# A change to a kernel

A Trainium2 kernel in raw Bass. Each change is traced through the code before it is run; then its result is given, and at the end why.

## The reference

~~~python
import numpy as np
import jax
import jax.numpy as jnp
def _softmax(x, axis=-1):
    return jax.nn.softmax(x, axis=axis)
def _gelu(x):
    return jax.nn.gelu(x, approximate=True)
def _silu(x):
    return jax.nn.silu(x)
def _sigmoid(x):
    return jax.nn.sigmoid(x)
def _layernorm(x, axis=-1, eps=1e-05):
    m = jnp.mean(x, axis=axis, keepdims=True)
    v = jnp.var(x, axis=axis, keepdims=True)
    return (x - m) / jnp.sqrt(v + eps)
def _scatter_add(tgt, idx, src, axis=0):
    return tgt.at[idx].add(src)
def _segment_sum(src, seg, n):
    return jax.ops.segment_sum(src, seg, n)
kernel_name = 'mk_seq_postln_d1_jaxref_r4_94fb8f'
def setup_inputs(seed: int=0):
    np.random.seed(seed)
    _w = jnp.asarray
    def _L0_attn_setup():
        import math
        import jax, jax.numpy as jnp
        import numpy as np
        N_EMBD = 256
        N_HEAD = 16
        NUM_BUCKETS = 32
        MAX_DISTANCE = 128
        def _relative_position_bucket(relative_position, num_buckets=NUM_BUCKETS, max_distance=MAX_DISTANCE):
            rp = -jnp.minimum(relative_position, 0)
            max_exact = num_buckets // 2
            is_small = rp < max_exact
            rp_large = max_exact + (jnp.log(rp.astype(jnp.float32) / max_exact + 1e-10) / math.log(max_distance / max_exact) * (num_buckets - max_exact)).astype(jnp.int32)
            rp_large = jnp.minimum(rp_large, num_buckets - 1)
            return jnp.where(is_small, rp, rp_large)
        key = jax.random.key(seed)
        ks = jax.random.split(key, 6)
        B, T, C = (4, 512, N_EMBD)
        s_in = 1.0 / math.sqrt(C)
        x = jax.random.normal(ks[0], (B, T, C), dtype=jnp.float32)
        W_attn = jax.random.normal(ks[1], (3 * C, C), dtype=jnp.float32) * s_in
        b_attn = jnp.zeros((3 * C,), dtype=jnp.float32)
        W_proj = jax.random.normal(ks[2], (C, C), dtype=jnp.float32) * s_in
        b_proj = jnp.zeros((C,), dtype=jnp.float32)
        rel_emb = jax.random.normal(ks[3], (NUM_BUCKETS, N_HEAD), dtype=jnp.float32) * 0.02
        return {'x': x, 'W_attn': W_attn, 'b_attn': b_attn, 'W_proj': W_proj, 'b_proj': b_proj, 'rel_emb': rel_emb}
    _L0_attn_in = _L0_attn_setup()
    def _L0_ffn_setup():
        import jax, jax.numpy as jnp
        import numpy as np
        D_MODEL = 256
        HIDDEN = 1024
        N_ROUTING = 2
        key = jax.random.key(seed)
        ks = jax.random.split(key, 10)
        s = 0.02
        x = jax.random.normal(ks[0], (4, 1024, D_MODEL), dtype=jnp.float32)
        gate_w = jax.random.normal(ks[1], (N_ROUTING, D_MODEL), dtype=jnp.float32) * s
        w1 = jax.random.normal(ks[2], (N_ROUTING, D_MODEL, HIDDEN), dtype=jnp.float32) * s
        b1 = jax.random.normal(ks[3], (N_ROUTING, HIDDEN), dtype=jnp.float32) * s
        w2 = jax.random.normal(ks[4], (N_ROUTING, HIDDEN, D_MODEL), dtype=jnp.float32) * s
        b2 = jax.random.normal(ks[5], (N_ROUTING, D_MODEL), dtype=jnp.float32) * s
        sw1 = jax.random.normal(ks[6], (D_MODEL, HIDDEN), dtype=jnp.float32) * s
        sb1 = jax.random.normal(ks[7], (HIDDEN,), dtype=jnp.float32) * s
        sw2 = jax.random.normal(ks[8], (HIDDEN, D_MODEL), dtype=jnp.float32) * s
        sb2 = jax.random.normal(ks[9], (D_MODEL,), dtype=jnp.float32) * s
        return {'x': x, 'gate_w': gate_w, 'w1': w1, 'b1': b1, 'w2': w2, 'b2': b2, 'sw1': sw1, 'sb1': sb1, 'sw2': sw2, 'sb2': sb2}
    _L0_ffn_in = _L0_ffn_setup()
    _d = {'L0_attn_x': _L0_attn_in['x'], 'L0_attn_W_attn': _L0_attn_in['W_attn'], 'L0_attn_b_attn': _L0_attn_in['b_attn'], 'L0_attn_W_proj': _L0_attn_in['W_proj'], 'L0_attn_b_proj': _L0_attn_in['b_proj'], 'L0_attn_rel_emb': _L0_attn_in['rel_emb'], 'L0_ffn_gate_w': _L0_ffn_in['gate_w'], 'L0_ffn_w1': _L0_ffn_in['w1'], 'L0_ffn_b1': _L0_ffn_in['b1'], 'L0_ffn_w2': _L0_ffn_in['w2'], 'L0_ffn_b2': _L0_ffn_in['b2'], 'L0_ffn_sw1': _L0_ffn_in['sw1'], 'L0_ffn_sb1': _L0_ffn_in['sb1'], 'L0_ffn_sw2': _L0_ffn_in['sw2'], 'L0_ffn_sb2': _L0_ffn_in['sb2']}
    _x0 = _d['L0_attn_x']
    _d['L0_attn_x'] = jax.random.normal(jax.random.fold_in(jax.random.key(seed), 1), (4, 1024, 256), dtype=_x0.dtype)
    del _x0
    return _d
def reference(L0_attn_x, L0_attn_W_attn, L0_attn_b_attn, L0_attn_W_proj, L0_attn_b_proj, L0_attn_rel_emb, L0_ffn_gate_w, L0_ffn_w1, L0_ffn_b1, L0_ffn_w2, L0_ffn_b2, L0_ffn_sw1, L0_ffn_sb1, L0_ffn_sw2, L0_ffn_sb2):
    def _L0_attn_ref(x, W_attn, b_attn, W_proj, b_proj, rel_emb):
        import math
        import jax, jax.numpy as jnp
        import numpy as np
        N_EMBD = 256
        N_HEAD = 16
        NUM_BUCKETS = 32
        MAX_DISTANCE = 128
        def _relative_position_bucket(relative_position, num_buckets=NUM_BUCKETS, max_distance=MAX_DISTANCE):
            rp = -jnp.minimum(relative_position, 0)
            max_exact = num_buckets // 2
            is_small = rp < max_exact
            rp_large = max_exact + (jnp.log(rp.astype(jnp.float32) / max_exact + 1e-10) / math.log(max_distance / max_exact) * (num_buckets - max_exact)).astype(jnp.int32)
            rp_large = jnp.minimum(rp_large, num_buckets - 1)
            return jnp.where(is_small, rp, rp_large)
        B, T, C = x.shape
        H = N_HEAD
        D = C // H
        qkv = x @ W_attn.T + b_attn
        q, k, v = jnp.split(qkv, 3, axis=-1)
        q = q.reshape(B, T, H, D).transpose(0, 2, 1, 3)
        k = k.reshape(B, T, H, D).transpose(0, 2, 1, 3)
        v = v.reshape(B, T, H, D).transpose(0, 2, 1, 3)
        pos = jnp.arange(T)
        rel_pos = pos[None, :] - pos[:, None]
        buckets = _relative_position_bucket(rel_pos)
        rel_bias = rel_emb[buckets]
        rel_bias = rel_bias.transpose(2, 0, 1)[None]
        att = jnp.einsum('bhqd,bhkd->bhqk', q, k) * (1.0 / math.sqrt(D))
        att = att + rel_bias
        causal = jnp.tril(jnp.ones((T, T), dtype=bool))
        att = jnp.where(causal[None, None], att, -jnp.inf)
        att = jax.nn.softmax(att, axis=-1)
        y = jnp.einsum('bhqk,bhkd->bhqd', att, v)
        y = y.transpose(0, 2, 1, 3).reshape(B, T, C)
        y = y @ W_proj.T + b_proj
        return y
    def _L0_ffn_ref(x, gate_w, w1, b1, w2, b2, sw1, sb1, sw2, sb2):
        import jax, jax.numpy as jnp
        import numpy as np
        D_MODEL = 256
        HIDDEN = 1024
        N_ROUTING = 2
        B, S, D = x.shape
        xf = x.reshape(-1, D)
        gate_scores = xf @ gate_w.T
        gate_probs = jax.nn.softmax(gate_scores, axis=-1)
        top1 = jnp.argmax(gate_probs, axis=-1)
        one_hot = jax.nn.one_hot(top1, N_ROUTING, dtype=xf.dtype)
        masked = xf[None, :, :] * one_hot.T[:, :, None]
        h = jax.nn.relu(jnp.einsum('end,edh->enh', masked, w1) + b1[:, None, :])
        expert_out = jnp.einsum('enh,ehd->end', h, w2) + b2[:, None, :]
        routing_output = expert_out.sum(axis=0)
        shared = jax.nn.relu(xf @ sw1 + sb1) @ sw2 + sb2
        return (routing_output + shared).reshape(B, S, D)
    x = L0_attn_x
    x = _layernorm(x + _L0_attn_ref(x, L0_attn_W_attn, L0_attn_b_attn, L0_attn_W_proj, L0_attn_b_proj, L0_attn_rel_emb), axis=-1)
    x = _layernorm(x + _L0_ffn_ref(x, L0_ffn_gate_w, L0_ffn_w1, L0_ffn_b1, L0_ffn_w2, L0_ffn_b2, L0_ffn_sw1, L0_ffn_sb1, L0_ffn_sw2, L0_ffn_sb2), axis=-1)
    return x
_drawn_inputs = setup_inputs
def setup_inputs(seed=0):
    import zlib
    import numpy as np
    out = dict(_drawn_inputs(seed))
    spreads = {'L0_attn_b_attn': (0.0, 0.1), 'L0_attn_b_proj': (0.0, 0.1)}
    factors = {'L0_attn_rel_emb': 25.859, 'L0_ffn_b1': 5.17, 'L0_ffn_sb1': 6.774, 'L0_ffn_sb2': 2.81}
    for name, (base, spread) in spreads.items():
        noise = np.random.default_rng([zlib.crc32(name.encode()), seed]).standard_normal(out[name].shape)
        drawn = base * np.exp(spread * noise) if base else spread * noise
        out[name] = jnp.asarray(drawn.astype(out[name].dtype))
    for name, factor in factors.items():
        out[name] = (out[name] * factor).astype(out[name].dtype)
    return out
~~~

## The kernel

This version passes the check below. Parts that the changes do not touch are left out, as marked.

~~~python
from contextlib import ExitStack
import numpy as np
import concourse.bass as bass
from concourse import mybir
F32 = mybir.dt.float32
F32R = mybir.dt.float32r
I32 = mybir.dt.int32
BF16 = mybir.dt.bfloat16
ALU = mybir.AluOpType
ACT = mybir.ActivationFunctionType
AX = mybir.AxisListType
P = 128
B, T, C = 4, 1024, 256
H, D = 16, 16
HID = 1024
E = 2
KC = C // P
TT = 512
NB = TT // P
TILES = B * T // TT
TPB = T // TT
HC = HID // P
UH = 4
UNITS = H // UH
KB = T // P
BUCKETS = 32
WIN = 2 * P
NPART = 2
STACK = 3 * D
GUARD = 2
KROWS = STACK + GUARD
ROWS_H = 64
EPS = 1e-5
ROW = C + 8
SLOTS_D = B * T + TT
EXP_TILES = TILES + 1
MASKED = -1.0e30
EXP_TOP = 72.0
EXP_BOTTOM = 65.0
NORM_SLACK = 1.015
SELF_SLACK = 0.01
# ... lines 42 to 50 stand in the diff
def output_pieces():
    summed, out = set(), []
    for s, blocks in enumerate(STEPS):
        pieces = []
        for half, j, q, w, col in blocks:
            at = q
            while at < q + w:
                end = at + P
                while end < q + w and ((half, end) in summed) == ((half, at) in summed):
                    end += P
                last = s + 1 == HALF_END[half] and (half, j) == [x[:2] for x in blocks if x[0] == half][-1] and end == q + w
                fresh = at == q and not any(x[0] == half for x in summed)
                pieces.append((half, j, at, end - at, col + at - q, fresh, last))
                at = end
            summed |= {(half, x) for x in range(q, q + w, P)}
        out.append(pieces)
    return out
PIECES = output_pieces()
PAIRS = UH // 2
SLOTS = 3
PBUFS = 6
ST_DMAS = 10
SKEW = 16
AP_UNITS = 2
def near(step):
    out = []
    for half, j, q, w, col in step:
        first = TT * half + q - P * j
        if first < WIN:
            out.append((col, min(w, WIN - first), first))
    return out
NEAR_STEPS = [s for s in range(NSTEP) if near(STEPS[s])]
def bucket_rows():
# ... lines 84 to 89 left out
    rows = np.zeros((BUCKETS, 3 * P), np.float32)
    rows[bucket, np.arange(3 * P)] += 1
    rows[BUCKETS - 1] -= 1
    return rows
def build(nc, x, w_attn, b_attn, w_proj, b_proj, rel_emb, gate_w, w1, b1, w2, b2, sw1, sb1, sw2, sb2,
          buckets, out):
    with ExitStack() as ctx:
# ... lines 97 to 110 left out
        slots = ctx.enter_context(nc.psum_tensor("slots", [P, SLOTS, 2, TT], F32))
        o_ps = ctx.enter_context(nc.psum_tensor("o_ps", [P, 2, TT], F32))
        xs_d = dram("xs_d", [SLOTS_D, ROW], F32)
        base_d = dram("base_d", [SLOTS_D, C], F32)
        pad_row = sb("pad_row", [P, ROW])
        TILE_BYTES = NB * ROW * 4
# ... lines 117 to 127 left out
        with ExitStack() as held:
# ... lines 129 to 138 left out
            first = project_in(nc, ctx, ready, slots, o_ps, ident, wp_hi, wp_lo, bp_row, v_all, shared_at, y_at, bias_t, wide, neg_guard, guard_fill, qk_d, guard_d, pad_row, rs_at,
                               k_st, v_st, q_first, st_ld, x_tiles, w_attn, b_attn, w_proj, b_proj, rel_emb, buckets)
            exact = exact_maxima(nc, ctx, ready, slots, o_ps, ident, bias_t, wide, qk_d, guard_d, q_first, st_ld, shared_at)
            heads = attend(nc, ctx, ready, slots, o_ps, v_all, bias_t, neg_guard, y_t, qk_d, guard_d, k_st, v_st,
                           [q_first, q_second], st_ld, shared_at, shared_w, shared_raw, sw1, sw2, tile, divide, rs_row,
                           xs_d, base_d, pad_row)
        ffn = feed_forward(nc, ctx, ready, slots, o_ps, ident, shared_w, shared_raw, shared_at, y_at, xs_d, base_d, pad_row,
# ... lines 146 to 177 left out
class Ready:
    def __init__(self, nc, keep):
# ... lines 180 to 188 left out
        self.pads = sem("pads_ready")
# ... lines 190 to 193 left out
def load_parts(sp, q_rows, k_rows, first, k_st, q_st, loaded):
    for side in range(2):
        at = ROWS_H * side
        heads = slice(first + side, first + side + UH - 1, 2)
# ... lines 198 to 201 left out
def unit_rows(qk_d, b, g):
    rows = qk_d.rearrange("b c n (d h) t -> b c (n d) h t", d=D)
    q_rows = rows[bass.ds(b, 1), g // 2].rearrange("o r h t -> (o r) h t")
    k_rows = rows[bass.ds(b, 1), KC + g // 2].rearrange("o r h t -> (o r) h t")
    return q_rows, k_rows, UH * (g % 2)
def load_guard(sp, guard_d, b, g, q_st, loaded):
    rows = guard_d[bass.ds(b, 1)].rearrange("o g h t -> (o g) h t")
    for side in range(2):
        at = ROWS_H * side + STACK
        heads = slice(UH * g + side, UH * g + side + UH - 1, 2)
        sp.dma_start(q_st[at:at + GUARD].bitcast(F32), rows[:, heads]).then_inc(loaded, 16)
# ... lines 213 to 228 left out
def project_in(nc, keep, ready, slots, o_ps, ident, wp_hi, wp_lo, bp_row, v_all, shared_at, y_at, bias_t, wide, neg_guard, guard_fill, qk_d, guard_d, pad_row, rs_at,
               k_st, v_st, q_first, st_ld, x_tiles, w_attn, b_attn, w_proj, b_proj, rel_emb, buckets):
    HG = H // KC
    with ExitStack() as ctx:
# ... lines 233 to 245 left out
        xt = [sb("xt_hi", [P, TPB, KC, TT], F32R), overlay(nc, "xt_lo", [P, TPB, KC, TT], F32R, rs_at)]
        NC = 2 * KC
        parts = overlay(nc, "parts", [P, 2, NC, NPART, TT], F32R, y_at)
        member = sb("member", [P, 32], BF16)
        squares = overlay(nc, "squares", [P, NC, TT], BF16, shared_at + 3 * quarter)
        selfs = overlay(nc, "selfs", [P, KC, TT], BF16, shared_at + 3 * quarter + NC * TT * 2)
# ... lines 252 to 254 left out
        tops = sb("tops", [1, 16])
# ... lines 256 to 284 left out
        def sync(sp):
# ... lines 286 to 299 left out
            def spread_bias():
                sp.wait_ge(dist_sb, 1)
                sp.dma_start(bias_rows.rearrange("p h x -> h p x"),
                             by_dist[:, :].unsqueeze(1).to_broadcast([H, SKEW, 3 * P])).then_inc(dist_out, 16)
# ... lines 304 to 308 left out
            def body(b, before, after):
                for t in range(TPB):
                    n = TPB * b + t
                    if after:
# ... lines 313 to 315 left out
                    if not before and t == 0:
                        spread_bias()
                    for c in range(NC):
                        dst = qk_d[bass.ds(b, 1), c, :, :, TT * t:TT * t + TT].rearrange("o n p t -> p (o n) t")
                        sp.wait_ge(low_ok, NC * n + c + 1)
                        sp.dma_start(dst, parts[:, t, c].bitcast(F32)).then_inc(stored[t], 16)
# ... lines 322 to 333 left out
            for part in range(GUARD):
# ... lines 335 to 337 left out
                sp.dma_start(guard_d[1:B, part].rearrange("b h t -> b (h t)").rearrange("b (p n) -> p b n", p=P),
                             src.unsqueeze(1).to_broadcast([P, B - 1, P])).then_inc(ready.guard_rows, 16)
        def gpsimd(pool):
# ... lines 341 to 350 left out
            pool.memset(pad_row[:, 0:C], 0.0).then_inc(ready.ones, 1)
            pool.memset(pad_row[:, C:ROW], float(B * T)).then_inc(ready.ones, 1)
            def body(b, before, after):
# ... lines 354 to 363 left out
            pool.wait_ge(bias_in, 16 * P // SKEW)
            pool.affine_select(out=bias_t[:, :, :], in_=bias_t[:, :, :], compare_op=ALU.is_ge, fill=MASKED,
                               base=0, pattern=[[0, H], [1, WIN]], channel_multiplier=-1).then_inc(bias_ok, 1)
            body(B - 1, True, False)
        def scalar(act):
            def high_x(n, t, waits):
                act.wait_ge(xt_ps, n + 1)
                if waits:
                    act.wait_ge(v_ps, n - 1)
                nc.scalar.activation(xt[0][:, t], slots[:, 0], ACT.Copy).then_inc(xt_h, 1)
            high_x(0, 0, False)
            for n in range(8):
                act.wait_ge(wt_ps, n + 1)
                nc.scalar.activation(order(high_of(n), n), as_kept(n), ACT.Copy, scale=scale_of(n)).then_inc(wt_hi, 1)
            act.wait_ge(qkb_ok, 2)
            def body(b, before, after):
                for t in range(TPB):
                    n = TPB * b + t
                    for c in range(NC):
                        if c == NC - 1 and (t + 1 < TPB or after):
                            high_x(n + 1, (t + 1) % TPB, t or before)
                        m = NC * n + c
                        act.wait_ge(qk_ps, m + 1)
                        if c == 0 and before:
                            act.wait_ge(stored[t], 16 * NC * b)
                            act.wait_ge(self_ok, KC * (n - 1))
                        nc.scalar.activation(parts[:, t, c, 0], slots[:, 1 + c // 2, c % 2], ACT.Identity,
                                             bias=qk_bias[:, c:c + 1]).then_inc(high_ok, 1)
                        if c == 0 and n:
                            act.wait_ge(norm_ps, n)
                        act.wait_ge(high_ok, m + 1)
                        nc.scalar.activation(squares[:, c], parts[:, t, c, 0].bitcast(F32), ACT.Square).then_inc(sq_ok, 1)
# ... lines 396 to 401 stand in the diff
            dve.wait_ge(member_ok, 1)
            dve.tensor_reduce(member[:, 0:HG], ident[:, :].rearrange("p (d h) -> p h d", h=HG), AX.X, ALU.max
                              ).then_inc(member_ok, 1)
            def take_norms(n):
                dve.wait_ge(norm_ps, n + 1)
                dve.tensor_reduce(top_norm[:, bass.ds(n, 1)], norm_bank, AX.X, ALU.max).then_inc(normed, 1)
                dve.tensor_reduce(low_self[:, bass.ds(n, 1)], self_bank, AX.X, ALU.min).then_inc(normed, 1)
            def low_x(n, t):
                dve.wait_ge(xt_h, n + 1)
                dve.tensor_tensor(xt[1][:, t], slots[:, 0], xt[0][:, t].bitcast(F32), ALU.subtract).then_inc(xt_l, 1)
            def low_w(n):
                dve.wait_ge(wt_hi, n + 1)
                if n >= KC:
                    dve.tensor_tensor(order(low_of(n), n), as_kept(n), order(high_of(n), n).bitcast(F32), ALU.subtract
                                      ).then_inc(wt_lo, 1)
                    return
                for k in range(KC):
                    ins = dve.scalar_tensor_tensor(order(low_of(n), n)[:, k], as_kept(n)[:, k], scale_of(n),
                                                   order(high_of(n), n)[:, k].bitcast(F32), ALU.mult, ALU.subtract)
                ins.then_inc(wt_lo, 1)
            low_x(0, 0)
            for n in range(6):
                low_w(n)
            dve.wait_ge(ld_small, 16 * 5)
            dve.tensor_copy(qkb_perm[:, :].rearrange("n (d h) -> n d h", h=HG),
                            qkb_row[:, :].rearrange("n (h d) -> n d h", h=HG)).then_inc(perm_ok, 1)
            low_w(6)
            low_w(7)
            dve.wait_ge(qkb_ps, 1)
            dve.tensor_copy(qk_bias[:, :], o_ps[:, 1, 0:2 * KC]).then_inc(qkb_ok, 1)
            dve.wait_ge(qkb_ok, 1)
            dve.tensor_scalar(qk_bias[:, 0:KC], qk_bias[:, 0:KC], float(D) ** -0.5, None, ALU.mult).then_inc(qkb_ok, 1)
# ... lines 434 to 439 left out
            def keep_v(n, bank):
                dve.wait_ge(v_ps, n + 1)
                dve.tensor_tensor(v_all[:, bass.ds(NB * n, NB), :], bank.rearrange("p a (k c) -> p (a k) c", c=C),
                                  bv_row[:, :].unsqueeze(1).to_broadcast([P, NB, C]), ALU.add).then_inc(v_ev, 1)
            def body(b, before, after):
                for t in range(TPB):
                    n = TPB * b + t
                    for c in range(NC):
                        if c == 0 and n:
                            take_norms(n - 1)
                        if c == NC - 2 and (t + 1 < TPB or after):
# ... lines 451 to 454 left out
                    if after:
# ... lines 456 to 462 left out
            def value(i):
                return tops[:, i:i + 1]
# ... lines 465 to 489 left out
            everywhere = neg_guard[:, 0:1].to_broadcast([P, P])
# ... lines 491 to 495 left out
        def tensor(pe):
# ... lines 497 to 541 left out
            def body(b, before, after):
                for t in range(TPB):
                    n = TPB * b + t
                    pe.wait_ge(xt_l, n + 1)
                    for c in range(NC):
                        if c == 1 and (t or before):
                            norms(n - 1)
                        if t or before:
# ... lines 550 to 559 left out
                    elif after:
                        turn.b = b + 1
                        turn(n + 1, 0)
                    if not after:
# ... lines 564 to 579 left out
            pe.matmul(slots[:, 0, 0, 0:1], one_row[:, :], tops[:, 12:13], start=True, stop=True).then_inc(guard_ps, 1)
        return Stage(sync, gpsimd, scalar, vector, tensor)
def exact_maxima(nc, keep, ready, slots, o_ps, ident, bias_t, wide, qk_d, guard_d, q_first, st_ld, shared_at):
    HG = H // KC
    STEPS_C = HG * KB
    PARTS_DMAS = 8
    with ExitStack() as ctx:
# ... lines 587 to 599 left out
        def sync(sp):
            rows = qk_d.rearrange("b c n (d h) t -> b c (n d) h t", h=HG)
            sp.wait_ge(ready.wide, 1)
            with sp.If(sp.value_load(wide[:, :], min_val=0, max_val=1) != 0):
# ... lines 604 to 606 left out
                with sp.Fori(0, B) as b:
                    with sp.Fori(0, KC) as c:
                        q_rows = rows[bass.ds(b, 1), bass.ds(c, 1)].rearrange("o e r h t -> (o e r) h t")
                        k_rows = rows[bass.ds(b, 1), bass.ds(KC + c, 1)].rearrange("o e r h t -> (o e r) h t")
# ... lines 611 to 620 left out
        def vector(dve):
            dve.wait_ge(ready.wide, 1)
            with dve.If(dve.value_load(wide[:, :], min_val=0, max_val=1) != 0):
# ... lines 624 to 630 left out
                with dve.Fori(0, B) as b:
                    with dve.Fori(0, KC) as c:
                        for h in range(HG):
                            for qb in range(KB):
# ... lines 635 to 638 left out
                                width = P * (qb + 1) - first
# ... lines 640 to 642 left out
                                dve.tensor_tensor(row[:, first:first + width], row[:, first:first + width],
                                                  bias_q[:, bass.ds(c * HG + h, 1), WIN - width:WIN].rearrange("p o x -> p (o x)"),
# ... lines 645 to 656 left out
        def tensor(pe):
            pe.wait_ge(ready.wide, 1)
            with pe.If(pe.value_load(wide[:, :], min_val=0, max_val=1) != 0):
# ... lines 660 to 673 left out
                with pe.Fori(0, B) as b:
                    with pe.Fori(0, KC) as c:
                        for h in range(HG):
                            if h % UH == 0:
                                pe.wait_ge(all_ld, 16 * PARTS_DMAS * (2 * (KC * b + c) + h // UH + 1))
                            for qb in range(KB):
                                k = KB * h + qb
                                pe.wait_ge(maxed, STEPS_C * (KC * b + c) + k + 1)
                                for a in range(qb // NB + 1):
                                    w = min(P * (qb + 1) - TT * a, TT)
                                    at = ROWS_H * (h % 2)
                                    ins = pe.matmul(slots[:, k % 2, a, 0:w],
                                                    q_all[at:at + STACK, h % UH // 2, P * qb:P * qb + P],
                                                    k_all[at:at + STACK, h % UH // 2, TT * a:TT * a + w],
                                                    start=True, stop=True)
                                ins.then_inc(scored, 1)
                    pe.wait_ge(maxed, KC * STEPS_C * (b + 1) + 2)
                    pe.wait_ge(neg_ok, b + 1)
                    pe.transpose(o_ps[:, 0, 0:P], most[:, :], ident[:, :]).then_inc(most_ps, 1)
                pe.wait_ge(neg_ok, B + 1)
                pe.wait_ge(neg_out, 16 * GUARD * (B + 1) + 32)
        return Stage(sync, idle, idle, vector, tensor)
def attend(nc, keep, ready, slots, o_ps, v_all, bias_t, neg_guard, y_t, qk_d, guard_d, k_st, v_st, q_st, st_ld, shared_at,
           shared_w, shared_raw, sw1, sw2, tile, divide, rs_row, xs_d, base_d, pad_row):
    with ExitStack() as ctx:
        def sb(name, shape, dt=F32):
            return ctx.enter_context(nc.sbuf_tensor(name, shape, dt))
        def sem(name):
            return keep.enter_context(nc.semaphore(name))
        probs = sb("probs", [P, PBUFS, 2, TT])
        o_sb = overlay(nc, "o_sb", [P, UNITS, T], F32, shared_at)
        sums, rsums = divide.sums, divide.rsums
        rsum_d = nc.dram_tensor("rsum_d", [UH, UNITS, T], F32, kind="Internal").ap()
        ones_ok = ready.ones; v_in = sem("v_in")
        s_ps = sem("s_ps"); biased = sem("biased"); exped = sem("exped"); pv_read = ready.outputs; o_ev = sem("o_ev")
        sum_in = sem("sum_in")
        rsum_ok = sem("rsum_ok"); rs_out = sem("rs_out")
        sw_ld = sem("sw_ld"); sw_high = sem("sw_high"); sw_low = ready.shared_low
        SU = NSTEP * PAIRS
# ... lines 713 to 719 stand in the diff
            sp.dma_start(rsum_d.rearrange("j g (k q) -> (j g k) q", q=P), rsums[:, :]).then_inc(rs_out, 16)
            sp.wait_ge(rs_out, 16 * (b + 1))
            sp.wait_ge(y_norm, b + 1)
            for j in range(UH):
                for g2 in range(2):
                    base = D * (UH * g2 + j)
                    sp.dma_start(rs_row[base:base + D], rsum_d[j, g2::2, :].partition_broadcast(D)
                                 ).then_inc(rs_in, 16)
        def sync(sp):
            def load_stacks(b, g):
                buf = g % 2
                if g >= 2:
                    sp.wait_ge(s_ps, SB * b + SU * (g - 1))
                elif not (isinstance(b, int) and b == 0):
                    sp.wait_ge(s_ps, SB * b - SU * (1 - g))
                if g == AP_UNITS and b == 0:
                    sp.wait_ge(ready.guard_rows, 32 * GUARD)
                load_parts(sp, *unit_rows(qk_d, b, g), k_st[:, buf], q_st[buf], st_ld[buf])
                load_guard(sp, guard_d, b, g, q_st[buf], st_ld[buf])
            def move_unit(b, g):
                dst = sp.snap(b * T) if not isinstance(b, int) else b * T
                sp.wait_ge(o_ev, 2 * (UNITS * b + g + 1))
                for j in range(UH):
                    base = D * (UH * (g % 2) + j)
                    sp.dma_start(y_t[base:base + D, g // 2, bass.ds(dst, T)], o_sb[32 * j:32 * j + D, g, :]
                                 ).then_inc(y_out[g], 16)
            def move_sums(b):
                sp.wait_ge(o_ev, 2 * UNITS * (b + 1))
                for j in range(UH):
                    sp.dma_start(sums[UNITS * KB * j:UNITS * KB * (j + 1), :],
                                 o_sb[32 * j + D:32 * j + D + 1].rearrange("o g (k q) -> o (g k) q", q=P)
                                 ).then_inc(sum_in, 16)
            for t in range(TPB):
                sp.wait_ge(ready.stored[t], 16 * 2 * KC * B)
            load_stacks(0, 1)
            sp.wait_ge(ready.norms, TILES)
            for i, src in enumerate((sw1, sw2)):
# ... lines 757 to 774 stand in the diff
                move_unit(b, 0)
                load_stacks(b, 3)
                move_unit(b, 1)
                if after:
                    load_stacks(b + 1, 0)
                move_unit(b, 2)
                if after:
                    load_stacks(b + 1, 1)
                else:
                    sp.wait_ge(v_in, UNITS * B)
                    tile.load_x(sp, 0)
                    tile.load_x(sp, 1)
            batches(sp, B - 1, body)
            move_sums(B - 1)
            move_unit(B - 1, UNITS - 1)
        def sync_end(sp):
            spread_sums(sp, B - 1)
        def gpsimd(pool):
            pool.sem_inc(y_norm, 1)
            tile.load_b1(pool)
            def body(b, before, after):
                if before:
                    divide.batch(pool, b - 1)
            batches(pool, B - 1, body)
            pool.wait_ge(v_in, UNITS * B)
            pool.wait_ge(y_norm, 2)
            tile.first_high_y(pool)
            tile.residual(pool, 0)
            tile.low_y(pool, 0)
            tile.residual(pool, 1)
        def scalar(act):
            act.wait_ge(ready.guard, 1)
            def body(b, before, after):
                for g in range(UNITS):
                    for s in range(NSTEP):
                        w = sum(x_[3] for x_ in STEPS[s])
                        for pair in range(PAIRS):
                            k = SU * g + PAIRS * s + pair
                            if s in NEAR_STEPS:
                                act.wait_ge(biased, NEAR_U * (UNITS * b + g) + PAIRS * NEAR_STEPS.index(s) + pair + 1)
                            else:
                                act.wait_ge(s_ps, SB * b + k + 1)
                            if k >= PBUFS or before:
                                act.wait_ge(pv_read, SB * b + k - PBUFS + 1)
                            dst, src = probs[:, k % PBUFS, :, 0:w], slots[:, k % SLOTS, :, 0:w]
                            if before or g >= AP_UNITS:
                                nc.scalar.activation(dst, src, ACT.Exp).then_inc(exped, 1)
                            else:
                                nc.scalar.activation(dst, src, ACT.Exp, bias=neg_guard[:, 0:1]).then_inc(exped, 1)
# ... lines 824 to 827 left out
                act.wait_ge(y_out[g], 16 * UH * B)
            act.wait_ge(sum_in, 16 * UH * B)
            nc.scalar.activation(shared_w[0][:, 0], shared_raw[:, 0], ACT.Copy).then_inc(sw_high, 1)
            tile.high_x1(act, 0, NB)
            nc.scalar.activation(shared_w[0][:, 1], shared_raw[:, 1], ACT.Copy).then_inc(sw_high, 1)
        def vector(dve):
            def load_v(b, g):
                src = v_all[:, bass.ds(KB * b, KB), UH * D * g:UH * D * (g + 1)]
                dve.tensor_copy(v_st[:, g, :, :, 0:D], src.rearrange("p k (h d) -> p k h d", d=D)).then_inc(v_in, 1)
            def evacuate(b, g, half):
                dve.wait_ge(pv_read, SB * b + SU * g + PAIRS * HALF_END[half])
                if half == 0 and not (isinstance(b, int) and b == 0):
                    dve.wait_ge(y_out[g], 16 * UH * b)
                    dve.wait_ge(sum_in, 16 * UH * b)
                dve.tensor_copy(o_sb[:, g, TT * half:TT * half + TT], o_ps[:, half]).then_inc(o_ev, 1)
            def invert(b):
                dve.wait_ge(sum_in, 16 * UH * (b + 1))
                dve.wait_ge(y_norm, b + 1)
                dve.reciprocal(rsums[:, :], sums[:, :]).then_inc(rsum_ok, 1)
            def shared_low(i):
                dve.wait_ge(sw_high, i + 1)
                dve.tensor_tensor(shared_w[1][:, i], shared_raw[:, i], shared_w[0][:, i].bitcast(F32), ALU.subtract
                                  ).then_inc(sw_low, 1)
            dve.wait_ge(ready.bias, 1)
            def between(b, g, s, pair, before, after):
                if (s, pair) == (0, 1) and not before and g == 0:
                    dve.wait_ge(ready.v, TPB)
                    load_v(0, 0)
                if (s, pair) == EVAC1:
                    if g >= 1:
                        evacuate(b, g - 1, 1)
                    elif before:
                        evacuate(b - 1, UNITS - 1, 1)
# ... lines 861 to 874 stand in the diff
                    for s in range(NSTEP):
                        if s in NEAR_STEPS:
                            for pair in range(PAIRS):
                                k = SU * g + PAIRS * s + pair
                                dve.wait_ge(s_ps, SB * b + k + 1)
                                h0 = UH * g + 2 * pair
                                for col, w, first in near(STEPS[s]):
                                    tile = slots[:, k % SLOTS, :, col:col + w]
                                    ins = dve.tensor_tensor(tile, tile, bias_t[:, h0:h0 + 2, first:first + w], ALU.add)
                                ins.then_inc(biased, 1)
                                between(b, g, s, pair, before, after)
                        else:
                            for pair in range(PAIRS):
                                between(b, g, s, pair, before, after)
            batches(dve, B - 1, body)
            evacuate(B - 1, UNITS - 1, 1)
            tile.norm1(dve, 0)
            invert(B - 1)
            tile.norm1_end(dve, 0)
            shared_low(0)
            tile.low_x1(dve, 0, NB)
            shared_low(1)
        def tensor(pe):
            def scores(b, i, pair, first):
                g, s = i // NSTEP, i % NSTEP
                buf = g % 2
                k = PAIRS * i + pair
                if s == 0 and pair == 0:
                    pe.wait_ge(st_ld[buf], 16 * ST_DMAS * (2 * b + g // 2 + 1))
                if k >= SLOTS:
                    pe.wait_ge(exped, SB * b + k - SLOTS + 1)
                elif not first:
                    last = max(x_ for x_ in range(SB) if x_ % SLOTS == k)
                    pe.wait_ge(exped, SB * b - SB + last + 1)
                for half, j, q, w, col in STEPS[s]:
                    q0 = TT * half + q
                    for h in range(2):
                        at = ROWS_H * h
                        ins = pe.matmul(slots[:, k % SLOTS, h, col:col + w],
                                        k_st[at:at + KROWS, buf, pair, P * j:P * j + P],
                                        q_st[buf][at:at + KROWS, pair, q0:q0 + w], start=True, stop=True)
                ins.then_inc(s_ps, 1)
            def outputs(b, i, before):
                g, s = i // NSTEP, i % NSTEP
                k = PAIRS * i
                pieces = PIECES[s]
                if s == 0:
                    if i == 0 and not before:
# ... lines 923 to 925 left out
                for i2, (half, j, q, w, col, first, last) in enumerate(pieces):
                    if first and (before or g):
# ... lines 928 to 939 left out
            def ahead(b, i, pair, before, after):
                n = UNITS * NSTEP
                if i < n:
                    scores(b, i, pair, not before)
                elif after:
                    scores(b + 1, i - n, pair, False)
            def body(b, before, after):
                for i in range(UNITS * NSTEP):
                    for pair in range(PAIRS):
                        ahead(b, i + 2, pair, before, after)
                    outputs(b, i, before)
# ... lines 951 to 979 left out
def tile_steps(nc, ctx, slots, ident, y_t, wp_hi, wp_lo, bp_row, work_at, TILE_BYTES, x_tiles, b1_d, divide):
# ... lines 981 to 987 left out
    x1 = [place(f"x1_{i}", 1 + i, [P, NB, ROW], F32) for i in range(2)]
    base = place("base", 3, [P, NB, C], F32)[:, :, :]
    yh, yl, xt_hi, xt_lo = (place(name, 4 + i, [P, KC, TT], F32R)[:, :, :]
                            for i, name in enumerate(("yh", "yl", "x1t_hi", "x1t_lo")))
    xs_sb = [place(f"xs_sb{i}", 4 + i, [P, NB, ROW], F32) for i in range(2)]
# ... lines 993 to 1014 left out
    def residual(pool, t):
        pool.wait_ge(x_ld2[t % 2], 16 * (t // 2 + 1))
        pool.tensor_tensor(x_sb[t % 2], x_sb[t % 2], bp_row[:, :].unsqueeze(1).to_broadcast([P, NB, C]), ALU.add).then_inc(xb_ok, 1)
    def first_high_y(pool):
        pool.tensor_copy(yh, y_t[:, :, 0:TT]).then_inc(yh_ok, 1)
# ... lines 1020 to 1022 left out
    def high_y(act, t):
        act.wait_ge(proj_ps, t)
        if t * TT == (B - 1) * T:
# ... lines 1026 to 1118 left out
def feed_forward(nc, ctx, ready, slots, o_ps, ident, shared_w, shared_raw, shared_at, y_at, xs_d, base_d, pad_row, out_rows, gate_w,
# ... lines 1120 to 1145 left out
    h_f = sb("h_f", [P, 2, TT]); h_hi = sb("h_hi", [P, 3, TT], F32R); h_lo = sb("h_lo", [P, 3, TT], F32R)
# ... lines 1147 to 1154 left out
    second = sb("second", [1, EXP_TILES]); row_f = sb("row_f", [1, EXP_TILES]); full = sb("full", [1, 2])
    expert_i = sb("expert_i", [1, EXP_TILES], I32)
    row_i = sb("row_i", [1, EXP_TILES], I32)
# ... lines 1158 to 1179 left out
    LAST_U = TILES + EXP_TILES - 1
# ... lines 1181 to 1202 left out
    def cols(t):
        return slice(NB * t, NB * t + NB)
    def sync_start(sp):
        sp.wait_ge(ready.outputs, NSTEP * PAIRS * UNITS * B)
# ... lines 1207 to 1211 left out
    def sync(sp):
        for n in range(E * 4):
# ... lines 1214 to 1217 left out
            else:
                src = w2[e][TT * (k - 2):TT * (k - 2) + TT, :].rearrange("(k p) c -> p k c", p=P)
# ... lines 1220 to 1230 left out
        def load_rows(j):
            nk = blocks(FIRST + j)
            src = xs_d[bass.ds(rows_of(j), P * nk)].rearrange("(k p) c -> p k c", p=P)
            sp.dma_start(xs_sb[j % 2][:, 0:nk, :], src).then_inc(xs_ld[j % 2], 16)
        def load_base(j):
            nk = blocks(FIRST + j)
            src = base_d[bass.ds(rows_of(j), P * nk)].rearrange("(k p) c -> p k c", p=P)
# ... lines 1238 to 1250 left out
        load_base(0)
        load_base(1)
        for j in range(EXP_TILES - 2):
            sp.wait_ge(xt_ps2, FIRST + j + 1)
            sp.wait_ge(id_ok, j + 1)
            load_rows(j + 2)
            sp.wait_ge(l1_ps, HC * (FIRST + j + 1))
            load_weights(j + 2)
            sp.wait_ge(acc_ok, NB * (FIRST + j + 1))
            load_base(j + 2)
        sp.wait_ge(out_done, 16 * (NB * TILES + blocks(LAST_U)))
    def gpsimd(pool):
        tile.low_y(pool, 1)
        pool.wait_ge(ready.outputs, NSTEP * PAIRS * UNITS * B)
        pool.memset(every_m[:, :], 1.0).then_inc(made, 1)
        pool.wait_ge(made, 1)
        pool.affine_select(out=before_m[:, :], in_=every_m[:, :], compare_op=ALU.is_gt, fill=0.0, base=0,
                           pattern=[[1, P]], channel_multiplier=-1).then_inc(made, 1)
        pool.iota(token_id[:, :], pattern=[[P, TILES * NB]], base=0, channel_multiplier=1,
                  allow_small_or_imprecise_dtypes=True).then_inc(made, 1)
        pool.iota(tile_start[:, :], pattern=[[TT, TILES]], base=TT // 2, channel_multiplier=0,
                  allow_small_or_imprecise_dtypes=True).then_inc(made, 1)
        for i in range(2):
            pool.memset(x1[i][:, :, C + 1:ROW], 0.0).then_inc(made, 1)
        def scatter(rows, src, t, done):
            for k in range(NB):
                pool.indirect_dma_start(rows[:, :], bass.IndirectOffsetOnAxis(slot_i[:, t % 2, k:k + 1], 0),
                                        src[:, k, :], None).then_inc(done, 16)
        def put_base(t):
            pool.wait_ge(acc_ok, NB * (t + 1))
            scatter(base_d, base, t, bs_done)
        def put_rows(t):
            pool.wait_ge(slot_ok, t + 1)
# ... lines 1284 to 1290 stand in the diff
                             ).then_inc(b1_ok, 1)
        divide.batch(pool, B - 1)
        for t in range(LAST_T):
            if t:
                put_base(t - 1)
            if t + 2 < TILES:
                tile.residual(pool, t + 2)
            put_rows(t)
        put_rows(LAST_T)
        put_base(LAST_T - 1)
        pool.wait_ge(route_ok, 2)
        pool.wait_ge(tile.ld_b1, 16 * M)
        expert = [pool.value_load(expert_i[0:1, j:j + 1], min_val=0, max_val=1) for j in range(2)]
        for j in range(2):
            own_b1(j, expert[j])
        put_base(LAST_T)
        def put_out(j):
            for k in range(blocks(FIRST + j)):
                if j == EXP_TILES - 1 or k == 0:
                    pool.wait_ge(o_ok, NB * j + (k + 1 if j == EXP_TILES - 1 else NB))
                pool.indirect_dma_start(out_rows[:, :], bass.IndirectOffsetOnAxis(id_i[:, j % 2, k:k + 1], 0),
                                        o_out[:, k, :], None, bounds_check=B * T - 1, oob_is_err=False
                                        ).then_inc(out_done, 16)
        pool.wait_ge(const_ok, 1)
        for j in range(EXP_TILES):
            if j < 2:
                e = expert[j]
            else:
                e = pool.value_load(expert_i[0:1, j:j + 1], min_val=0, max_val=1)
                pool.wait_ge(hf_ok, HC * (FIRST + j - 1))
                own_b1(j, e)
            pool.wait_ge(xs_ld[j % 2], 16 * (j // 2 + 1))
            if j >= 2:
# ... lines 1324 to 1327 left out
            pool.tensor_tensor(bs_sb[j % 2][:, 0:nk, :], bs_sb[j % 2][:, 0:nk, :],
                               other_row[:, bass.ds(e, 1), :].to_broadcast([P, nk, C]), ALU.add).then_inc(bs_ok, 1)
            if j:
                put_out(j - 1)
        put_out(EXP_TILES - 1)
    def scalar(act):
# ... lines 1334 to 1337 left out
        def root2_last(k):
            act.wait_ge(mv2_ok, NB * (EXP_TILES - 1) + k + 1)
# ... lines 1340 to 1373 left out
    def vector(dve):
# ... lines 1375 to 1404 left out
        def place(t):
# ... lines 1406 to 1410 left out
            if t == LAST_T:
# ... lines 1412 to 1414 left out
                halved = second[:, TILES:EXP_TILES]
# ... lines 1416 to 1419 left out
                dve.tensor_scalar(full[:, 1:2], full[:, 0:1], -float(TT), float(TT * TILES), ALU.mult, ALU.add
# ... lines 1421 to 1423 left out
                dve.scalar_tensor_tensor(row_f[:, 0:TILES], second[:, 0:TILES], float(TT), tile_start[:, :], ALU.mult, ALU.add
                                         ).then_inc(first_ok, 1)
                dve.wait_ge(first_ok, 7)
                dve.tensor_scalar(row_f[:, 0:TILES], row_f[:, 0:TILES], -float(TT // 2), None, ALU.add).then_inc(first_ok, 1)
                dve.scalar_tensor_tensor(row_f[:, TILES:EXP_TILES], halved, float(TT // 2), full[:, 1:2], ALU.mult, ALU.add
# ... lines 1429 to 1473 left out
        def finish():
            j = EXP_TILES - 1
# ... lines 1476 to 1539 left out
    def tensor(pe):
        def constants():
# ... lines 1542 to 1544 left out
            for e in range(E):
                for k in range(HC):
                    for i, (a, w) in enumerate(PRODUCTS):
                        ins = pe.matmul(slots[:, 1, e, 0:C],
                                        (rb_hi, rb_lo)[a][:, e, k:k + 1].to_broadcast([P, P]),
# ... lines 1550 to 1638 left out
def token(t):
    return bass.ds(t * TT, TT)
# ... lines 1641 to 1658 left out
~~~

## The check

Each version is built for the chip and then run in the instruction-level simulator with its race detector on. The run must end, and the outputs must be finite and agree with the reference within bounds. A version can fail by a data race, a semaphore race, a deadlock, NaN or inf, wrong values, a read of memory that it has not written, or a refusal by the build. The simulator fills memory that was never written with NaN and refuses most reads of bytes that still belong to an earlier tile.

## Change 1, to the kernel above

~~~diff
--- before.py
+++ after.py
@@ -42,9 +42,10 @@
 WHOLE = [[(half, j, 0, TT, 0) for j in range(KB) if P * j <= TT * half] for half in range(TPB)]
 WIDE, MIDDLE, NARROW = ([(half, NB * half + i, P * i, TT - P * i, col) for half in range(TPB)]
                         for i, col in ((1, 0), (2, 0), (3, TT - P)))
-STEPS = [[x] for x in WHOLE[0]] + [[WIDE[0], NARROW[0]]]
-STEPS += [[MIDDLE[0], MIDDLE[1][:4] + (TT // 2,)]]
-STEPS += [[x] for x in WHOLE[1]] + [[WIDE[1], NARROW[1]]]
+FAR_LEFT, FAR_RIGHT = ((1, 0, q, TT // 2, TT // 2) for q in (0, TT // 2))
+STEPS = [[WHOLE[1][1]], [WHOLE[1][3]], [WHOLE[1][2]]] + [[x] for x in WHOLE[0]]
+STEPS += [[WIDE[0], NARROW[0]], [WIDE[1], NARROW[1]]]
+STEPS += [[MIDDLE[0], FAR_LEFT], [WHOLE[1][4]], [MIDDLE[1], FAR_RIGHT]]
 NSTEP = len(STEPS)
 HALF_END = [max(s for s in range(NSTEP) if any(x[0] == half for x in STEPS[s])) + 1 for half in range(TPB)]
 HALF_START = [min(s for s in range(NSTEP) if any(x[0] == half for x in STEPS[s])) for half in range(TPB)]
@@ -396,6 +397,7 @@
             batches(act, B - 1, body)
             act.wait_ge(wide_ok, 5)
             nc.scalar.activation(tops[:, 5:6], tops[:, 4:5], ACT.Sqrt).then_inc(root_ok, 1)
+            nc.scalar.activation(tops[:, 14:15], tops[:, 4:5], ACT.Exp, scale=-1.0)
         def vector(dve):
             dve.memset(member[:, :], 0.0).then_inc(member_ok, 1)
             dve.wait_ge(ident_ok, 1)
@@ -713,7 +715,7 @@
         SB = SU * UNITS
         NEAR_U = len(NEAR_STEPS) * PAIRS
         HG = H // KC
-        EVAC1, EVAC0, EVAC0_FIRST, REST, INVERT = (1, 1), (4, 0), (5, 1), (3, 1), (5, 0)
+        EVAC1, EVAC0, REST, INVERT = (1, 1), (NSTEP - 1, 1), (3, 1), (0, 1)
         y_out, rs_in, y_norm = divide.y_out, divide.rs_in, divide.y_norm
         def spread_sums(sp, b):
             sp.wait_ge(rsum_ok, b + 1)
@@ -757,18 +759,22 @@
                 sp.dma_start(shared_raw[:, i].rearrange("p (k c) -> p k c", c=src.shape[1]),
                              src.rearrange("(k p) c -> p k c", p=P)).then_inc(sw_ld, 16)
             def put_pads(n):
-                rows = slice(TT * n, TT * n + TT)
-                sp.dma_start(xs_d[rows].rearrange("(k p) c -> p k c", p=P),
-                             pad_row[:, :].unsqueeze(1).to_broadcast([P, NB, ROW])).then_inc(ready.pads, 16)
-                sp.dma_start(base_d[rows].rearrange("(k p) c -> p k c", p=P),
-                             pad_row[:, 0:C].unsqueeze(1).to_broadcast([P, NB, C])).then_inc(ready.pads, 16)
+                if n == 0:
+                    sp.dma_start(xs_d[0:TT].rearrange("(k p) c -> p k c", p=P),
+                                 pad_row[:, :].unsqueeze(1).to_broadcast([P, NB, ROW])).then_inc(ready.pads, 16)
+                else:
+                    sp.wait_ge(ready.pads, 16)
+                    lines = xs_d.rearrange("(n r) c -> n (r c)", n=EXP_TILES)
+                    sp.dma_start(lines[n].rearrange("(a x) -> a x", a=16),
+                                 lines[0].rearrange("(a x) -> a x", a=16)).then_inc(ready.pads, 16)
             sp.wait_ge(ones_ok, 3)
             def body(b, before, after):
                 if before:
                     move_sums(b - 1)
                     move_unit(b - 1, UNITS - 1)
+                load_stacks(b, 2)
+                if before:
                     spread_sums(sp, b - 1)
-                load_stacks(b, 2)
                 if after:
                     for n in range(EXP_TILES * b // (B - 1), EXP_TILES * (b + 1) // (B - 1)):
                         put_pads(n)
@@ -861,14 +867,14 @@
                     else:
                         for g_ in range(1, UNITS):
                             load_v(0, g_)
-                if (s, pair) == (EVAC0 if g else EVAC0_FIRST):
+                if (s, pair) == EVAC0:
                     evacuate(b, g, 0)
                 if (s, pair) == REST:
                     if g >= 1 and after:
                         load_v(b + 1, g - 1)
                     if g == 0 and before:
                         load_v(b, UNITS - 1)
-                if (s, pair) == INVERT and g == 0 and before:
+                if (s, pair) == INVERT and g == 1 and before:
                     invert(b - 1)
             def body(b, before, after):
                 for g in range(UNITS):
@@ -1284,7 +1290,7 @@
             pool.wait_ge(id_col, t + 1)
             if t == 0:
                 pool.wait_ge(made, 6)
-                pool.wait_ge(ready.pads, 32 * EXP_TILES)
+                pool.wait_ge(ready.pads, 16 * EXP_TILES)
             scatter(xs_d, x1[t % 2], t, xs_done[t % 2])
         def own_b1(j, e):
             pool.tensor_copy(b1_cur[:, j % 2, :], b1_c[:, bass.ds(1 + e, 1), :].rearrange("p o k -> p (o k)")
~~~

### Trace

1. The hunks, in order:
   - STEPS is reordered. FAR_LEFT and FAR_RIGHT split WHOLE[1][0] into two 256-wide pieces. This touches slots, probs, o_ps, NEAR_STEPS, HALF_END and PIECES.
   - An ACT Exp from `tops[:, 4:5]` to `tops[:, 14:15]` is added, with no increment.
   - EVAC0 becomes (NSTEP - 1, 1), EVAC0_FIRST goes away, and INVERT becomes (0, 1).
   - `put_pads` fills only xs_d, by one SBUF store and eight DRAM-to-DRAM copies. The base_d stores are gone.
   - `load_stacks(b, 2)` moves ahead of `spread_sums`.
   - The DVE hooks follow, with invert at g == 1.
   - The pads wait changes from 32 to 16 times EXP_TILES.

2. Coverage of STEPS. The new list is 0 W1[1], 1 W1[3], 2 W1[2], 3 W0[0], 4 WIDE0+NARROW0, 5 WIDE1+NARROW1, 6 MIDDLE0+FAR_LEFT, 7 W1[4], 8 MIDDLE1+FAR_RIGHT. NSTEP stays 9. Half 0 gets j = 0..3 and half 1 gets j = 0..7, with j = 0 as q 0..255 and q 256..511. The widths are 512, 384+128 or 256+256, so `w` is always 512, and FAR at column 256 does not meet MIDDLE at column 0. Every key block is present once.

3. Near bias. `first = TT * half + q - P * j` gives 384 for step 0, 128 for step 1 and 256 for step 2. Each diagonal block gives 0, and the FAR pieces give 512 and 768. NEAR_STEPS = [1, 3, 4, 5, 6, 7, 8], and ACT and NEAR_U both use that list. For steps 0 and 2 ACT waits on `s_ps` directly, and DVE does not touch those slots. The mask and bias agree.

4. PIECES. Half 1 is fresh at step 0 with q 0..511, and half 0 is fresh at step 3 with q 0..511. Each start therefore covers its bank before any narrower piece adds to it. FAR pieces read probs at `col + at - q` = 256. `last` falls on MIDDLE0 at step 6 (HALF_END[0] = 7) and on FAR_RIGHT at step 8 (HALF_END[1] = 9). Within a half there is one `first` and one `last`. The start is first in its bank, as the Trainium skill's PSUM page asks.

5. Can the earlier start of half 1 lock up? In unit g, outputs at step 0 overwrite o_ps half 1. They need `evacuate(b, g - 1, 1)`, which DVE runs at (1, 1) after biasing pair 1 of step 1. PE issues those scores two steps ahead, at i = 9g - 1. Pair 1 there is k = 18g + 3, and it waits for exp of index 18g. That is a non-near step which needs pv_read only up to index 18g - 6, from step 9g - 3. The chain resolves. The PE wait itself, after `if first and (before or g):`, is left out. Evacuations still alternate half 0 of g, then half 1 of g, so the o_ev numbering is unchanged.

6. EVAC0 at (8, 1) waits for pv_read SU*g + 14, that is outputs through step 6. PE issues these at i = 6, after the scores of step 8 and before anything that needs DVE beyond step 8. The o_sb reuse waits on y_out and sum_in for the earlier batch. Both come from `move_sums(b - 1)` and the unit moves, which need only evacuations done by (1, 1) of unit 0. No cycle.

7. Invert at unit 1, (0, 1). It waits for sum_in 64*b. SP's `move_sums(b - 1)` needs o_ev 8*b, reached at unit 0's (1, 1). SP then meets `load_stacks(b, 2)`, which waits for s_ps SB*b + 18. All unit 0 scores are issued before unit 1 stalls on DVE, so this resolves and `spread_sums` receives rsum_ok. Buffer 0 of q_st and k_st is free at that count. `sums` is rewritten only after the prior rsum_ok wait on SP. Orders hold.

8. load_v. At (0, 1) of batch 0 DVE no longer waits on s_ps, but `ready.v, TPB` still guards v_all. At REST (3, 1), `load_v(b + 1, g - 1)` follows the EVAC1 wait for every output of unit g - 1. It closes on that pv_read wait.

9. The added Exp. ACT waits for `wide_ok, 5` and reads tops[4] as Sqrt does. The negated non-negative argument cannot overflow if tops[4] is a square, as its Sqrt suggests. The question is whether column 14 has another user, or whether tops' bytes are reused before the write ends. The DVE lines that fill tops and many of the allocations are left out. In attend the next ACT work is on the same queue. No fault shows in the printed lines.

10. xs_d pads. SLOTS_D = 4608 = 9 * 512, and each line is 512 * 264 = 135168 elements = 16 * 8448. n = 0 posts 16, and the copy for n = 1 is issued only after `sp.wait_ge(ready.pads, 16)` with nothing else in flight. That wait can therefore be met only by the first store. For n = 2..8 it is already met. The trips are 0-2, 3-5, 6-8, and the total of 144 equals 16 * EXP_TILES. Each xs_d row, pad id included, is written before the scatter.

11. base_d pads. Removed: `sp.dma_start(base_d[rows]..., pad_row[:, 0:C]...)`. Who writes base_d now? In the printed lines only `scatter(base_d, base, t, bs_done)`, by slot_i, one row per token: 8 * 512 = 4096 rows out of 4608. Who reads it? `load_base(j)` takes `base_d[bass.ds(rows_of(j), P * nk)]`, whole blocks. The out_done total, NB * TILES + blocks(LAST_U), means 32 blocks plus those of the last unit. With even one block in the last unit that is more than 4096 rows, so unless tiles overlap some rows read are pads. Those rows are never written.

12. What follows for those rows. The loads read NaN-filled bytes meant for bs_sb, on which `pool.tensor_tensor(bs_sb..., other_row...)` would compute. The final indirect store drops ids of B*T through `bounds_check=B * T - 1`, so the outputs may stay clean. The read itself is still of memory that nothing wrote, which the check names as a failure. feed_forward receives `pad_row`, and its left-out lines could use it; no printed line there fills base_d.

13. Weighing. The schedule changes, the pad count and the DRAM copies close. The unwritten pad rows of base_d are met on every schedule, at the first `load_base` whose tile holds a pad. Next in rank comes NaN on the way through the Pool add. After that comes the unsignalled Exp, possible only through lines not shown. The forecast is a failure by reading never-written base_d rows; a pass would require the check to tolerate reads whose results are dropped.

Verdict before the run: it reads memory that it has not written, or goes out of bounds (chance of passing: 39 in 100).

### Result

The version produced NaN or inf.

~~~text
NonfiniteError: base_d has 15104 nan elements, 11.5234375%
~~~

## Trying a fix

Step 11 found it: the base_d stores left `put_pads`. The 15104 elements are 59 rows of C = 256, and 11.5234375% of 131072 makes the operand one 512-row `load_base` block. A repair must write all of base_d before `scatter`; copying there keeps the change's method.

~~~diff
--- before.py
+++ after.py
@@ -763,9 +763,12 @@
                     sp.dma_start(xs_d[0:TT].rearrange("(k p) c -> p k c", p=P),
                                  pad_row[:, :].unsqueeze(1).to_broadcast([P, NB, ROW])).then_inc(ready.pads, 16)
+                    sp.dma_start(base_d[0:TT].rearrange("(k p) c -> p k c", p=P),
+                                 pad_row[:, 0:C].unsqueeze(1).to_broadcast([P, NB, C])).then_inc(ready.pads, 16)
                 else:
-                    sp.wait_ge(ready.pads, 16)
-                    lines = xs_d.rearrange("(n r) c -> n (r c)", n=EXP_TILES)
-                    sp.dma_start(lines[n].rearrange("(a x) -> a x", a=16),
-                                 lines[0].rearrange("(a x) -> a x", a=16)).then_inc(ready.pads, 16)
+                    sp.wait_ge(ready.pads, 32)
+                    for filled in (xs_d, base_d):
+                        lines = filled.rearrange("(n r) c -> n (r c)", n=EXP_TILES)
+                        sp.dma_start(lines[n].rearrange("(a x) -> a x", a=16),
+                                     lines[0].rearrange("(a x) -> a x", a=16)).then_inc(ready.pads, 16)
             sp.wait_ge(ones_ok, 3)
             def body(b, before, after):
@@ -1291,5 +1294,5 @@
             if t == 0:
                 pool.wait_ge(made, 6)
-                pool.wait_ge(ready.pads, 16 * EXP_TILES)
+                pool.wait_ge(ready.pads, 32 * EXP_TILES)
             scatter(xs_d, x1[t % 2], t, xs_done[t % 2])
         def own_b1(j, e):
~~~

Two stores fill line 0 of xs_d and base_d. The wait for 32 needs both whole, since no copy is yet issued. Eight copies per tensor bring the total to 288 = 32 * EXP_TILES, which Pool awaits before any scatter. A base_d line has 131072 = 16 * 8192 elements, so the split is exact. The remaining risk is a later fault that the NaN stop hid, perhaps in the left-out feed_forward lines or the final values; it looks small. Chance of passing: 88 in 100.

The patched version passed the check.

The run confirms that the refilled rows and the count of 288 pass; it was not run on a chip. The patch cures the fault and keeps the DRAM copies, but gives up the halved number of pad DMAs. "A repair must write all of base_d before `scatter`" is too strong: only rows that `load_base` reads and no scatter writes need a fill, and such a fill could come later, before that read. The message does not name `load_base`; that reading is likely.

## Why change 1 failed

The rule comes from the check: memory never written holds NaN, and a block read takes every row of its block, pad or token. The passing kernel was protected by the removed `sp.dma_start(base_d[rows]...` in `put_pads`, which wrote every base_d tile before the scatter laid token rows over it.

On a chip the pad rows would hold stale bytes. The printed arithmetic is per row, and the store's `bounds_check=B * T - 1` is there to drop pad ids, so the output is likely unharmed; the lines that form the ids are left out. Not run.

The trace in hindsight. The cause was reached: step 11 decided it, asking who writes base_d once the pad stores are gone. The trace called it a read of unwritten memory; the run reports it as NaN in base_d. The result settles step 12's doubt whether a left-out line of feed_forward fills the pads: none filled them all. Step 12's clean outputs remain not run. Step 5's PE wait and step 9's other users of tops rested on left-out lines; the patched version keeps that STEPS order and that Exp, and it passed. The trace named no certain second fault.

To carry over. When a change to a padding routine drops a buffer's fill, compare the rows its remaining writers reach with the rows its block reads fetch, even if the pad results are discarded later.
